# A change to a kernel

A Trainium2 kernel in raw Bass. Each change is traced through the code before it is run; then its result is given, and at the end why.

## The inputs

From the reference program:

~~~python
kernel_name = 'mk_hybrid_d2_jaxref_r8_49b8dd'
~~~

The reference program's inputs, by name, type and shape:

~~~text
L0_attn_a_x: float32 [4, 256, 256]
L0_attn_a_Wq: float32 [256, 256]
L0_attn_a_Wk: float32 [256, 256]
L0_attn_a_Wv: float32 [256, 256]
L0_attn_a_Wg: float32 [256, 256]
L0_attn_a_Wp: float32 [256, 256]
L0_attn_b_norm_scale: float32 [256]
L0_attn_b_conv_w: float32 [256, 1, 4]
L0_attn_b_conv_b: float32 [256]
L0_attn_b_in_proj_w: float32 [768, 256]
L0_attn_b_dt_bias: float32 [256]
L0_attn_b_head_mix: float32 [16, 16]
L0_attn_b_out_proj_w: float32 [256, 256]
L0_ffn_w_gate: float32 [256, 8]
L0_ffn_w1: float32 [8, 256, 512]
L0_ffn_w3: float32 [8, 256, 512]
L0_ffn_w2: float32 [8, 512, 256]
L1_attn_a_W_qkv: float32 [768, 256]
L1_attn_a_b_qkv: float32 [768]
L1_attn_a_W_out: float32 [256, 256]
L1_attn_a_b_out: float32 [256]
L1_attn_b_Wq: float32 [256, 2048]
L1_attn_b_Wk: float32 [256, 2048]
L1_attn_b_Wv: float32 [256, 2048]
L1_attn_b_Wa: float32 [256, 2048]
L1_attn_b_ba: float32 [2048]
L1_attn_b_Wb: float32 [256, 16]
L1_attn_b_bb: float32 [16]
L1_attn_b_Wg: float32 [256, 2048]
L1_attn_b_Wo: float32 [2048, 256]
L1_attn_b_qconv_w: float32 [2048, 4]
L1_attn_b_qconv_b: float32 [2048]
L1_attn_b_kconv_w: float32 [2048, 4]
L1_attn_b_kconv_b: float32 [2048]
L1_attn_b_vconv_w: float32 [2048, 4]
L1_attn_b_vconv_b: float32 [2048]
L1_attn_b_ln_g: float32 [128]
L1_attn_b_ln_b: float32 [128]
L1_ffn_w_ln1: float32 [256]
L1_ffn_wq: float32 [256, 256]
L1_ffn_bq: float32 [256]
L1_ffn_wk: float32 [256, 256]
L1_ffn_bk: float32 [256]
L1_ffn_wv: float32 [256, 256]
L1_ffn_bv: float32 [256]
L1_ffn_wo: float32 [256, 256]
L1_ffn_w_ln2: float32 [256]
L1_ffn_w_router: float32 [256, 8]
L1_ffn_w_gate_e: float32 [8, 256, 176]
L1_ffn_w_up_e: float32 [8, 256, 176]
L1_ffn_w_down_e: float32 [8, 176, 256]
L1_ffn_w_sh_gate: float32 [256, 704]
L1_ffn_w_sh_up: float32 [256, 704]
L1_ffn_w_sh_down: float32 [704, 256]
L1_ffn_w_sh_eg: float32 [256, 1]
~~~

## The kernel

This version passes the check below. Parts that the changes do not touch are left out, as marked.

~~~python
import numpy as np
import concourse.bass as bass
from concourse import mybir
from contextlib import ExitStack
FP32 = mybir.dt.float32
PART = mybir.dt.float32r
BF16 = mybir.dt.bfloat16
ALU = mybir.AluOpType
ACT = mybir.ActivationFunctionType
AX = mybir.AxisListType
P = 128
B, T, D = 4, 256, 256
# ... lines 13 to 15 left out
NB = 512
# ... lines 17 to 20 left out
class Chain:
    def __init__(self, engine, sem):
        self.engine, self.sem, self.count, self.base = engine, sem, 0, 0
    def then(self, instruction):
        self.count += 1
        instruction.then_inc(self.sem, 1)
        self.engine.wait_ge(self.sem, self.base + self.count)
class Core:
    def __init__(self, nc, ctx, args):
# ... lines 30 to 36 left out
        self.ident = sb("ident", [P, P])
        self.PS = ctx.enter_context(nc.psum_tensor("PS", [P, 8, NB], FP32))
# ... lines 39 to 41 left out
        self.core, self.nc, self.name = core, core.nc, name
# ... lines 43 to 57 left out
def setup(core):
    nc, s = core.nc, Stage(core, "setup")
    x_in, filled = s.sem("x_in"), s.sem("filled")
    with nc.Block() as block:
# ... lines 62 to 66 left out
        def _(pool):
            nc.gpsimd.memset(core.ident[:], 0.0).then_inc(filled, 1)
            pool.wait_ge(filled, 1)
            nc.gpsimd.affine_select(out=core.ident[:], in_=core.ident[:], compare_op=ALU.not_equal,
                                    fill=1.0, base=0, pattern=[[-1, P]],
# ... lines 72 to 83 left out
def norm(core, layer=True, rms_eps=None, weight=None):
    nc, X, XN, XT, PS = core.nc, core.X, core.XN, core.XT, core.PS
# ... lines 86 to 93 left out
    H = s.sb("H", [P, NT, D]) if rms_eps is not None else XN
    w_in, sumsq, rooted, scaled, turned, moved, chain_v = (s.sem(n) for n in (
        "w_in", "sumsq", "rooted", "scaled", "turned", "moved", "chain_v"))
    src = X if layer else XN
    with nc.Block() as block:
# ... lines 99 to 105 left out
        def _(dve):
            c = Chain(dve, chain_v)
# ... lines 108 to 127 left out
            else:
                c.then(last)
                c.then(nc.vector.tensor_tensor(rms[:], mv[:, :, 0], mv[:, :, 0], ALU.mult))
                nc.vector.tensor_tensor(rms[:], rms[:], mv[:, :, 1], ALU.add).then_inc(sumsq, 1)
# ... lines 132 to 163 left out
        def _(pe):
            pe.wait_ge(scaled, 1)
            for k in range(KD):
                for q in range(2):
                    for i in range(4):
                        last = nc.tensor.transpose(PS[:, 2 * k + q, i * P:(i + 1) * P],
                                                   H[:, 4 * q + i, k * P:(k + 1) * P], core.ident[:])
                    last.then_inc(turned, 1)
    s.end()
def linear_attention(core):
    nc, a, X, XT, PS = core.nc, core.a, core.X, core.XT, core.PS
# ... lines 175 to 185 left out
    with nc.Block() as block:
# ... lines 187 to 258 left out
        def _(pool):
            for b in range(B):
                pool.wait_ge(s_ev, b + 1)
                for j in range(2):
                    v = ST[:, b % 2, j, j * P:(j + 1) * P]
                    last = nc.gpsimd.affine_select(out=v, in_=v, compare_op=ALU.is_ge, fill=0.0, base=0,
# ... lines 265 to 267 left out
        def _(dve):
# ... lines 269 to 276 left out
            for i in range(NT):
                dve.wait_ge(y_mm, i + 1)
                nc.vector.tensor_tensor(X[:, i, :], PS[:, 4 + i % 4, 0:D], X[:, i, :],
                                        ALU.add).then_inc(y_ev, 1)
    s.end()
def top2(core, s, dve, c, p, weights, rank):
    nc = core.nc
    bc = lambda t: t[:].unsqueeze(2).broadcast_to([P, NT, E])
# ... lines 285 to 289 left out
    for r in range(2):
        c.then(nc.vector.tensor_reduce(m[:], src[:], AX.X, ALU.max))
        c.then(nc.vector.tensor_tensor(eq[:], src[:], bc(m), ALU.is_equal))
        c.then(nc.vector.tensor_tensor(eq[:], eq[:], rank[:].unsqueeze(1).broadcast_to([P, NT, E]), ALU.mult))
        c.then(nc.vector.tensor_reduce(m[:], eq[:], AX.X, ALU.max))
        c.then(nc.vector.tensor_tensor(oh[:, r], eq[:], bc(m), ALU.is_equal))
        if r == 0:
            c.then(nc.vector.scalar_tensor_tensor(rest[:], oh[:, 0], -2.0, src[:], ALU.mult, ALU.add))
            src = rest
    c.then(nc.vector.tensor_tensor(oh[:, 0], oh[:, 0], oh[:, 1], ALU.add))
    return nc.vector.tensor_tensor(weights, oh[:, 0], p[:], ALU.mult)
def moe(core, a="L0_ffn_"):
    nc, args, X, XT, PS = core.nc, core.a, core.X, core.XT, core.PS
    I = 512
# ... lines 304 to 326 left out
    g_in, r_mm, tanh_d, sub_d, exp_d, chain_v, route_d = (s.sem(n) for n in (
        "g_in", "r_mm", "tanh_d", "sub_d", "exp_d", "chain_v", "route_d"))
    w_in = [s.sem("w_in0"), s.sem("w_in1")]
    up_mm, silu_d, h_d, dn_mm, dn_d = (s.sem(n) for n in ("up_mm", "silu_d", "h_d", "dn_mm", "dn_d"))
    xh_d, xl_d, wh_d, wl_d, hh_d, hl_d = (s.sem(n) for n in ("xh_d", "xl_d", "wh_d", "wl_d", "hh_d", "hl_d"))
    G = NH * MI
    with nc.Block() as block:
# ... lines 334 to 350 left out
        def _(pe):
# ... lines 352 to 360 left out
            def expert(j, r, first):
                pe.wait_ge(wh_d, 2 * j + r + 1)
                pe.wait_ge(wl_d, 2 * j + r + 1)
                for n in range(NH):
                    for m in range(MI):
# ... lines 366 to 374 left out
                        last.then_inc(up_mm, 1)
# ... lines 376 to 393 left out
        def _(act):
# ... lines 395 to 409 left out
            def expert(j, r, first):
                for g in range(G):
                    act.wait_ge(up_mm, (2 * j + r) * G + g + 1)
# ... lines 413 to 450 left out
        def _(dve):
            c = Chain(dve, chain_v)
# ... lines 453 to 457 left out
            nc.vector.tensor_tensor(logit[:], logit[:], mx[:].unsqueeze(2).broadcast_to([P, NT, E]),
                                    ALU.subtract).then_inc(sub_d, 1)
            dve.wait_ge(exp_d, 1)
            c.then(nc.vector.tensor_reduce(mx[:], prob[:], AX.X, ALU.add))
            c.then(nc.vector.reciprocal(mx[:], mx[:]))
            c.then(nc.vector.tensor_tensor(prob[:], prob[:], mx[:].unsqueeze(2).broadcast_to([P, NT, E]), ALU.mult))
            c.then(top2(core, s, dve, c, prob, weight[:].rearrange("p e i -> p i e"), rank))
            def expert(j, r, first):
# ... lines 466 to 471 left out
                for i in range(NT):
                    dve.wait_ge(dn_mm, (2 * j + r) * NT + i + 1)
                    nc.vector.scalar_tensor_tensor(X[:, i, :], PS[:, 4 + i % 4, 0:D],
                                                   weight[:, bass.ds(2 * j + r, 1), i], X[:, i, :],
                                                   ALU.mult, ALU.add).then_inc(dn_d, 1)
# ... lines 477 to 482 left out
def conv_scan(core):
    nc, a, X, XN, XT, PS = core.nc, core.a, core.X, core.XN, core.XT, core.PS
# ... lines 485 to 488 left out
    C = T // CH
# ... lines 490 to 514 left out
    w_in, c_in, ready, conv_d, xc_d, mm, dt_ev, rot_v, rot_s, g_ev, sp1, dt_d, clip_d, exp_d, cexp, fin, mix_mm, mix_d, y_mm, y_ev, chain_v, chain_p, swap_d, res_d = (
        s.sem(n) for n in (
            "w_in", "c_in", "ready", "conv_d", "xc_d", "mm", "dt_ev", "rot_v", "rot_s", "g_ev", "sp1", "dt_d", "clip_d",
            "exp_d", "cexp", "fin", "mix_mm", "mix_d", "y_mm", "y_ev", "chain_v", "chain_p", "swap_d", "res_d"))
# ... lines 519 to 524 left out
    with nc.Block() as block:
# ... lines 526 to 539 left out
        def _(pool):
# ... lines 541 to 554 left out
            nc.gpsimd.tensor_tensor(X[:], X[:], XN[:], ALU.add).then_inc(res_d, 1)
        @block.vector
        def _(dve):
            c = Chain(dve, chain_v)
# ... lines 559 to 564 left out
            for tau in range(TAPS):
                for k in range(KD):
# ... lines 567 to 570 left out
                    else:
                        last = nc.vector.scalar_tensor_tensor(o, x, CW[:, k, tau:tau + 1], o, ALU.mult, ALU.add)
# ... lines 573 to 576 left out
            c.then(nc.vector.tensor_reduce(IM[:], core.ident[:].rearrange("p (h d) -> p d h", d=HD), AX.X, ALU.add))
            dve.wait_ge(w_in, 64)
            for k in range(KD):
                c.then(nc.vector.tensor_tensor(KM[:, k].rearrange("p (m d) -> p m d", d=HD),
                                               HM[:, k].unsqueeze(2).broadcast_to([P, HEADS, HD]),
                                               IM[:].unsqueeze(1).broadcast_to([P, HEADS, HD]), ALU.mult))
            trig = lambda q: TRIG[:, q].unsqueeze(1).broadcast_to([P, NB // T, T])
            two = lambda t: t.rearrange("p (b t) -> p b t", t=T)
            for g, (i, m, n) in enumerate(JOBS):
# ... lines 586 to 589 left out
                if i == 3:
# ... lines 591 to 594 left out
                    nc.vector.tensor_tensor(o, o, VS[:, r], ALU.add).then_inc(rot_s, 1)
            dve.wait_ge(sp1, 2)
            c.then(nc.vector.tensor_tensor(flat(DT), flat(A1), flat(A2), ALU.add))
            c.then(nc.vector.tensor_scalar(flat(DT), flat(DT), 1e-3, 2.0, ALU.max, ALU.min))
            c.then(nc.vector.tensor_tensor_scan(flat(A1), KEEP[:], flat(DT), 0.0, ALU.mult, ALU.add))
            c.then(nc.vector.tensor_scalar(flat(A1), flat(A1), 20.0, 0.0, ALU.min, ALU.max))
            nc.vector.tensor_tensor(chunks(A2), chunks(A1), chunks(A1)[:, :, 0:1].broadcast_to([P, ROWS * C, CH]),
# ... lines 602 to 606 left out
            c.then(nc.vector.tensor_tensor_scan(ck(0), KEEPC[:], ck(2), 0.0, ALU.mult, ALU.add))
            c.then(nc.vector.tensor_scalar(ck(0), ck(0), 80.0, 0.0, ALU.min, ALU.max))
            c.then(nc.vector.tensor_tensor(CK[:, 1], CK[:, 0], CK[:, 0, :, 0:1].broadcast_to([P, ROWS, C]), ALU.subtract))
# ... lines 610 to 612 left out
            c.then(nc.vector.tensor_tensor_scan(flat(CUM), KEEP[:], flat(VR), 0.0, ALU.mult, ALU.add))
# ... lines 614 to 619 left out
            c.then(nc.vector.tensor_tensor_scan(ck(7), KEEPC[:], ck(6), 0.0, ALU.mult, ALU.add))
            c.then(nc.vector.tensor_tensor(ck(7), ck(7), ck(4), ALU.mult))
            dve.wait_ge(exp_d, 3)
            c.then(nc.vector.tensor_tensor(chunks(A1), chunks(A1), ck(7).unsqueeze(2).broadcast_to([P, ROWS * C, CH]),
                                           ALU.mult))
            nc.vector.tensor_tensor(flat(VR), flat(VR), flat(A1), ALU.add).then_inc(fin, 1)
# ... lines 626 to 632 left out
            for i in range(NT):
                dve.wait_ge(y_mm, i + 1)
                nc.vector.tensor_tensor(X[:, i, :], PS[:, 4 + i % 4, 0:D], X[:, i, :],
                                        ALU.add).then_inc(y_ev, 1)
        @block.scalar
        def _(act):
# ... lines 639 to 643 left out
            for g, (i, m, n) in enumerate(JOBS[:TILES]):
                act.wait_ge(mm, g + 1)
                cols = slice(n * NB, (n + 1) * NB)
                nc.scalar.activation(A2[:, m, cols], PS[:, g % 4, :], ACT.Abs, bias=DB[:, m:m + 1])
                nc.scalar.activation(A1[:, m, cols], PS[:, g % 4, :], ACT.Relu, bias=DB[:, m:m + 1]).then_inc(dt_ev, 1)
# ... lines 649 to 701 left out
def softmax_attention(core, q, k, v, bq, bk, bv, wo, bo, rope, swapped, dst):
    nc, XT, PS = core.nc, core.XT, core.PS
# ... lines 704 to 726 left out
    w_in, b_in, consts, mm, ev, rot, km_d, v_mm, v_ev, s_mm, max_d, exp_d, t_mm, t_ev, o_mm, o_ev, ot_mm, ot_ev, y_mm, y_ev, chain_v, chain_p, swap_d, bo_d, rs_d = (
        s.sem(n) for n in (
            "w_in", "b_in", "consts", "mm", "ev", "rot", "km_d", "v_mm", "v_ev", "s_mm", "max_d", "exp_d", "t_mm", "t_ev",
            "o_mm", "o_ev", "ot_mm", "ot_ev", "y_mm", "y_ev", "chain_v", "chain_p", "swap_d", "bo_d", "rs_d"))
# ... lines 731 to 750 left out
    with nc.Block() as block:
        @block.sync
        def _(sp):
# ... lines 754 to 763 left out
            row = lambda t: t.rearrange("(o n) -> o n", o=1).broadcast_to([P, D])
# ... lines 765 to 770 left out
        def _(pool):
# ... lines 772 to 774 left out
            c.then(nc.gpsimd.tensor_copy(IB[:], core.ident[:]))
            c.then(nc.gpsimd.affine_select(out=LOW[:], in_=LOW[:], compare_op=ALU.is_ge, fill=-1e30, base=0,
# ... lines 777 to 787 left out
            if bo is not None:
                pool.wait_ge(b_in, B_IN)
                nc.gpsimd.tensor_tensor(dst[:], dst[:], BV[:, 1].unsqueeze(1).broadcast_to([P, NT, D]),
                                        ALU.add).then_inc(bo_d, 1)
# ... lines 792 to 798 left out
        def _(pe):
# ... lines 800 to 833 left out
            def turn(u):
# ... lines 835 to 837 left out
                for i in range(4):
                    last = nc.tensor.transpose(PS[:, 3 + u % 2, i * P:(i + 1) * P],
                                               PR[:, u % 4, i * P:(i + 1) * P], core.ident[:])
# ... lines 841 to 863 left out
            for kk in range(KD):
                for n in range(NH):
                    for i in range(4):
                        last = nc.tensor.transpose(PS[:, 2 * kk + n, i * P:(i + 1) * P],
                                                   ON[:, 4 * n + i].rearrange("p h d -> p (h d)")[:, kk * P:(kk + 1) * P],
                                                   core.ident[:])
# ... lines 870 to 902 left out
        def _(dve):
            c = Chain(dve, chain_v)
            c.then(nc.vector.tensor_reduce(HMASK[:], core.ident[:].rearrange("p (h d) -> p h d", d=HD), AX.X, ALU.add))
            nc.vector.tensor_scalar(HMASK[:], HMASK[:], float(HD) ** -0.5, None, ALU.mult).then_inc(km_d, 1)
            if rope is not None:
# ... lines 908 to 910 left out
                trig = lambda x: TRIG[:, x].unsqueeze(1).broadcast_to([P, NB // T, T])
                for g, (i, m, n, cp) in enumerate(JOBS):
                    dve.wait_ge(mm, g + 1)
                    o = QK[:, i, m, n * NB:(n + 1) * NB]
                    if cp == 0:
                        nc.vector.scalar_tensor_tensor(two(o), two(PS[:, g % 4, :]), BC[:, i, m:m + 1], trig(0),
                                                       ALU.add, ALU.mult).then_inc(ev, 1)
                    else:
                        r = g // 2 % 2
                        nc.vector.scalar_tensor_tensor(two(RS[:, r]), two(PS[:, g % 4, :]), BS[:, i, m:m + 1], trig(1),
                                                       ALU.add, ALU.mult).then_inc(ev, 1)
                        dve.wait_ge(ev, g + 1)
                        nc.vector.tensor_tensor(o, o, RS[:, r], ALU.add).then_inc(rot, 1)
            else:
                dve.wait_ge(b_in, B_IN)
            for i in range(NT):
                dve.wait_ge(v_mm, i + 1)
                nc.vector.tensor_tensor(V[:, i, :, 0:HD], PS[:, 4 + i % 4, 0:D].rearrange("p (h d) -> p h d", d=HD),
                                        BV[:, 0].rearrange("p (h d) -> p h d", d=HD), ALU.add).then_inc(v_ev, 1)
# ... lines 930 to 942 left out
            def normalise(i):
# ... lines 944 to 946 left out
                nc.vector.tensor_tensor(ON[:, i], o[:, :, 0:HD],
                                        REC[:, i % 2].unsqueeze(2).broadcast_to([P, HEADS, HD]),
# ... lines 949 to 970 left out
            for i in range(NT):
                dve.wait_ge(y_mm, i + 1)
                nc.vector.tensor_tensor(dst[:, i, :], PS[:, 4 + i % 4, 0:D], dst[:, i, :],
                                        ALU.add).then_inc(y_ev, 1)
    s.end()
def routed_ffn(core):
    nc, a, X, XN, XT, PS = core.nc, core.a, core.X, core.XN, core.XT, core.PS
    I, SH = 176, 704
# ... lines 979 to 1006 left out
    g_in, r_mm, log_d, sub_d, exp_d, chain_v, route_d, wt_mm, wt_d, wt_out, res_d = (s.sem(n) for n in (
        "g_in", "r_mm", "log_d", "sub_d", "exp_d", "chain_v", "route_d", "wt_mm", "wt_d", "wt_out", "res_d"))
# ... lines 1009 to 1013 left out
    up_mm, silu_d, su_d, h_d, dn_mm, yt_ev, y_mm = (s.sem(n) for n in (
        "up_mm", "silu_d", "su_d", "h_d", "dn_mm", "yt_ev", "y_mm"))
# ... lines 1016 to 1024 left out
    def arrived(engine, sems, count, m):
        if m in GROUPS:
            engine.wait_ge(sems[GROUPS.index(m)], count(GROUPS.index(m)))
# ... lines 1028 to 1040 left out
    with nc.Block() as block:
        @block.sync
        def _(sp):
# ... lines 1044 to 1053 left out
            sp.wait_ge(wt_d, 1)
# ... lines 1055 to 1057 left out
            for i in range(len(GROUPS) - 1):
                if i > 2:
                    load(i)
                for m, lo, hi, r in PIECES:
                    if GROUPS[i] <= m < GROUPS[i + 1]:
                        sp.dma_start(CB[lo:hi, m, :], scratch[r:r + 1].rearrange("o i p -> o (i p)")
                                     .broadcast_to([hi - lo, N])).then_inc(r_in[i], 16)
# ... lines 1065 to 1068 left out
        def _(pool):
# ... lines 1070 to 1084 left out
            nc.gpsimd.tensor_tensor(X[:], X[:], XN[:], ALU.add).then_inc(res_d, 1)
            tiles(pool, tile, 0)
        @block.tensor
        def _(pe):
# ... lines 1089 to 1095 left out
            nc.tensor.transpose(PS[0:NT * R, 6, 0:P], weight[:].rearrange("p i r -> p (i r)"),
                                core.ident[:]).then_inc(wt_mm, 1)
            pe.wait_ge(wt_d, 1)
            pe.wait_ge(xh_d, 1)
            pe.wait_ge(xl_d, 1)
            def up(m, r, first):
                pe.wait_ge(uh_d, m + 1)
                pe.wait_ge(ul_d, m + 1)
                for n in range(NH):
# ... lines 1105 to 1113 left out
                    last.then_inc(up_mm, 1)
# ... lines 1115 to 1137 left out
            for i in range(NT):
                pe.wait_ge(yt_ev, KD * (i // 4 + 1))
                for k in range(KD):
                    last = nc.tensor.transpose(PS[:, 4 + i // 2, (i % 2) * D + k * P:(i % 2) * D + (k + 1) * P],
                                               YT[:, k, i * P:(i + 1) * P], core.ident[:])
# ... lines 1143 to 1145 left out
        def _(act):
# ... lines 1147 to 1153 left out
            act.wait_ge(wt_mm, 1)
            nc.scalar.copy(WT[:], PS[0:NT * R, 6, 0:P]).then_inc(wt_d, 1)
            def up_weights(m, r):
                if isinstance(m, int):
                    arrived(act, w_in, lambda i: 16, m)
                    if m >= 2:
                        act.wait_ge(up_mm, NH * m - NH)
                else:
                    act.wait_ge(up_mm, NH * m - NH)
                nc.scalar.copy(UW[0][:, r], W[:, bass.ds(m, 1), 0:UP].rearrange("p o n -> p (o n)")).then_inc(uh_d, 1)
            def tile(m, r):
# ... lines 1165 to 1168 left out
                for n in range(NH):
                    act.wait_ge(up_mm, NH * m + n + 1)
# ... lines 1171 to 1190 left out
        def _(dve):
            c = Chain(dve, chain_v)
# ... lines 1193 to 1199 left out
            nc.vector.tensor_tensor(logit[:], logit[:], mx[:].unsqueeze(2).broadcast_to([P, NT, E]),
                                    ALU.subtract).then_inc(sub_d, 1)
            dve.wait_ge(exp_d, 1)
            c.then(nc.vector.tensor_reduce(mx[:], prob[:], AX.X, ALU.add))
            c.then(nc.vector.reciprocal(mx[:], mx[:]))
            c.then(nc.vector.tensor_tensor(prob[:], prob[:], mx[:].unsqueeze(2).broadcast_to([P, NT, E]), ALU.mult))
            top2(core, s, dve, c, prob, weight[:, :, 0:E], rank).then_inc(route_d, 1)
            def tile(m, r):
# ... lines 1208 to 1210 left out
                for n in range(NH):
                    cols = slice(n * NB, (n + 1) * NB)
                    dve.wait_ge(up_mm, NH * m + n + 1)
                    nc.vector.tensor_tensor(SU[:, n, :], PS[:, 5 + 2 * n, :], CB[:, bass.ds(m, 1), cols]
# ... lines 1215 to 1222 left out
            for i in range(NT):
                dve.wait_ge(y_mm, i // 2 + 1)
                nc.vector.tensor_tensor(X[:, i, :], PS[:, 4 + i // 2, (i % 2) * D:(i % 2 + 1) * D], X[:, i, :], ALU.add)
    s.end()
def delta_attention(core):
    nc, a, X, XN, XT, PS = core.nc, core.a, core.X, core.XN, core.XT, core.PS
    H, HD, TAPS = 16, 128, 4
    BT, OC, C = 64, 32, 8
    NBLK, NO, NI = T // BT, BT // OC, OC // C
    NC = NO * NI
    BH = H * B
    SB_ = 4
    NS = BH // SB_
    WIN = BT + TAPS - 1
    NW = BH * BT // NB
    NR = 4
    PAIRS = C * (C + 1) // 2
    tri = lambda s: sum(C - r for r in range(s))
# ... lines 1241 to 1243 left out
    KQ = sb("KQ", [P, 2, NO, BH, OC])
    V = sb("V", [P, BH, BT])
    A = sb("A", [P, BH, BT])
    S = sb("S", [P, BH, HD])
    F = sb("F", [P, BH, 2, OC])
    M = sb("M", [P, 2, 2, BH, PAIRS])
    DD = sb("DD", [P, BH, PAIRS])
    DC = sb("DC", [P, BH, C + 1])
    DF = sb("DF", [P, BH, C + 1])
    AJ = sb("AJ", [P, BH, NI])
    AO = sb("AO", [P, BH])
    PJ = sb("PJ", [P, BH])
    TR = sb("TR", [P, 3, NB])
# ... lines 1257 to 1265 left out
    DS = flat3(X[:]).rearrange("p (n j t) -> p n j t", n=BH, j=NI)
    GR = flat3(XN[:]).rearrange("p (o h w) -> p o h w", o=NO, h=H)
    W = flat3(XT[:]).rearrange("p (n t) -> p n t", n=BH)
    room = lambda r: M[:, r].rearrange("p q n w -> p (q n w)")
    WH = room(1)[:, 0:2048].rearrange("p (r i k n) -> p r i k n", r=2, i=4, k=KD)
    TMP = room(1)[:, 2048:2048 + 6 * B * BT].rearrange("p (r i b t) -> p r i b t", r=2, i=3, b=B)
    RT = room(0)[:, 0:BH * BT]
# ... lines 1273 to 1275 left out
    WO = F[:].rearrange("p n q t -> p (n q t)").rearrange("p (h n) -> p h n", h=H)
    GATE = lambda g: KQ[:, g // 4, 0].rearrange("p n t -> p (n t)")[:, (g % 4) * NB:(g % 4 + 1) * NB]
    VF, AF = (t[:].rearrange("p n t -> p (n t)") for t in (V, A))
    YB = TR[:, 0, :].rearrange("p (i d) -> p i d", i=2)
    spill = nc.dram_tensor(f"spill_{outer.tag}", (P, NT * D), FP32, kind="Internal").ap()
    ydram = nc.dram_tensor(f"y_{outer.tag}", (NBLK, 2, P, D), FP32, kind="Internal").ap()
    gdram = nc.dram_tensor(f"gram_{outer.tag}", (NO, NI, 2, H, B, PAIRS), FP32, kind="Internal").ap()
# ... lines 1283 to 1285 left out
    with nc.Block() as block:
        @block.sync
        def _(sp):
# ... lines 1289 to 1297 left out
            sp.dma_start(BB[:], a[pre + "bb"].rearrange("(o h) -> o h", o=1).broadcast_to([P, H])).then_inc(c_in, 16)
# ... lines 1299 to 1303 left out
        def _(pool):
# ... lines 1305 to 1308 left out
            nc.gpsimd.memset(DC[:], 1.0)
# ... lines 1310 to 1314 left out
            for o in range(T // OC):
                for k in range(KD):
                    last = nc.tensor.matmul(PS[:, 0, o * H:(o + 1) * H], XB[:, k, o], WB[:, k, :],
                                            start=(k == 0), stop=(k == KD - 1))
            last.then_inc(z_mm, 1)
        @block.scalar
        def _(act):
            act.wait_ge(bias_d, 1)
            nc.scalar.activation(NBETA[:], NBETA[:], ACT.Sigmoid).then_inc(beta_d, 1)
        @block.vector
        def _(dve):
            for k in range(KD):
                last = nc.vector.tensor_copy(XB[:, k].rearrange("p o (b t) -> p b o t", b=B),
                                             XT[:, k].rearrange("p (b o t) -> p b o t", b=B, t=OC))
            last.then_inc(perm_d, 1)
            for k in range(KD):
                nc.vector.tensor_copy(XP[:, k, :, TAPS - 1:], XT[:, k].rearrange("p (b t) -> p b t", b=B))
            nc.vector.tensor_scalar(CEN[:], core.ident[:], -1.0 / HD, None, ALU.add)
            dve.wait_ge(z_mm, 1)
            nc.vector.tensor_tensor(NBETA[:], PS[:, 0, 0:T // OC * H].rearrange("p (o h) -> p o h", h=H),
                                    BB[:].unsqueeze(1).broadcast_to([P, T // OC, H]), ALU.add).then_inc(bias_d, 1)
            dve.wait_ge(beta_d, 1)
            nc.vector.tensor_scalar(NBETA[:], NBETA[:], -1.0, None, ALU.mult)
    for sem in (c_in, z_mm, beta_d, bias_d, spilt, perm_d):
        nc.gpsimd.sem_clear(sem)
    nc.all_engine_barrier()
    def one_block(n):
# ... lines 1342 to 1358 stand in the diff
            @block.sync
            def _(sp):
                outs = a["L1_attn_b_outs"]
                for h in range(H):
                    if h >= 2:
                        sp.wait_ge(p_mm, 4 * (h - 1))
                    sp.dma_start(WH[:, h % 2].rearrange("p i k n -> p (i k n)"),
                                 a["L1_attn_b_heads"][h]).then_inc(wh_in[h % 2], 16)
                def scatter(o, jj):
                    for t in range(C):
                        at = jj * C + t
                        rows = GR[at::OC, o].rearrange("p h (q u) -> p q h u", q=2)
                        for q in range(2):
                            sp.dma_start(gdram[o, jj, q].rearrange("h b w -> b h w")[:, :, tri(t):tri(t) + C - t],
                                         rows[:, q, :, at:(jj + 1) * C],
                                         allow_slow_non_contiguous=True).then_inc(sc_out[o * NI + jj], 16)
                def spread(ci):
                    o, jj = ci // NI, ci % NI
                    sp.wait_ge(sc_out[ci], 16 * 2 * C)
                    if ci >= 2:
                        sp.wait_ge(q_d, ci - 1)
                    sp.dma_start(room(ci % 2), gdram[o, jj].rearrange("q h b w -> (q h b w)")
                                 .rearrange("(o n) -> o n", o=1).broadcast_to([P, 2 * BH * PAIRS])).then_inc(m_in[ci % 2], 16)
                sp.wait_ge(gr_d, 2)
                scatter(0, 0)
                sp.wait_ge(p_mm, 4 * H)
                sp.wait_ge(act_d, 3 * H)
                spread(0)
                scatter(0, 1)
                spread(1)
                scatter(0, 2)
                scatter(0, 3)
                sp.wait_ge(gr_d, 4)
                for ci in range(2, NC):
                    if ci < NI + 2:
                        scatter(1, ci - 2)
                    spread(ci)
                    if ci >= NI:
                        j = ci - NI
                        sp.wait_ge(rest_mm, NI - 1)
# ... lines 1399 to 1405 stand in the diff
                sp.wait_ge(y_out, 16)
                for r in range(2):
                    sp.wait_ge(wh_in[r], 16 * H // 2)
                    sp.wait_ge(m_in[r], 16 * NC // 2)
                sp.wait_ge(wg_in, 64)
                sp.wait_ge(wo_in, 16)
            @block.gpsimd
            def _(pool):
                c = Chain(pool, chain_p)
                def decays(o):
                    av = A[:, :, o * OC:(o + 1) * OC].rearrange("p n (j t) -> p n j t", t=C)
                    if o:
                        pool.wait_ge(w_d, o * NI)
                        pool.wait_ge(sdec_d, o)
                    c.then(nc.gpsimd.memset(DS[:, :, :, C - 1:C], 1.0))
                    for t in reversed(range(C - 1)):
                        c.then(nc.gpsimd.tensor_tensor(DS[:, :, :, t], DS[:, :, :, t + 1], av[:, :, :, t + 1], ALU.mult))
                    c.then(nc.gpsimd.tensor_tensor(AJ[:], DS[:, :, :, 0], av[:, :, :, 0], ALU.mult))
                    c.then(nc.gpsimd.tensor_tensor(AO[:], AJ[:, :, 0], AJ[:, :, 1], ALU.mult))
                    for i in range(2, NI):
                        last = nc.gpsimd.tensor_tensor(AO[:], AO[:], AJ[:, :, i], ALU.mult)
                        if i < NI - 1:
                            c.then(last)
                    last.then_inc(ds_d, 1)
                def prepare(ci):
                    o, jj = ci // NI, ci % NI
# ... lines 1432 to 1435 left out
                    for t in range(C - 1, 0, -1):
                        last = nc.gpsimd.tensor_tensor(DD[:, :, tri(t - 1) + 1:tri(t)], DD[:, :, tri(t):tri(t + 1)],
                                                       step(t).broadcast_to([P, BH, C - t]), ALU.mult)
# ... lines 1439 to 1443 left out
                    q = M[:, ci % 2, 1]
                    if ci:
                        pool.wait_ge(base_d, ci)
                    c.then(nc.gpsimd.tensor_tensor(DC[:, :, 1:], DD[:, :, 0:C], step(0).broadcast_to([P, BH, C]), ALU.mult))
                    decay = DC
                    if jj:
# ... lines 1450 to 1453 left out
                        c.then(nc.gpsimd.tensor_tensor(DF[:], DC[:], p.unsqueeze(2).broadcast_to([P, BH, C + 1]), ALU.mult))
# ... lines 1455 to 1458 left out
                    cols = slice(jj * C, (jj + 1) * C)
                    for i in range(2):
                        c.then(nc.gpsimd.tensor_tensor(F[:, :, i, cols], F[:, :, i, cols], decay[:, :, i:i + C], ALU.mult))
                    nc.gpsimd.tensor_tensor(F[:, :, 0, cols], F[:, :, 0, cols], V[:, :, at:at + C], ALU.subtract).then_inc(fp_d, 1)
# ... lines 1463 to 1470 left out
                for ci in range(NC):
                    o, jj = ci // NI, ci % NI
                    if jj:
                        pool.wait_ge(wt_mm, NR * ci)
                        r = W[:, :, 0:jj * C]
                        nc.gpsimd.tensor_tensor(r, r, AJ[:, :, jj:jj + 1].broadcast_to([P, BH, jj * C]),
                                                ALU.mult).then_inc(wdec_d, 1)
                        pool.wait_ge(wdec_d, rests(o, jj))
                    if ci + 1 < NC:
                        prepare(ci + 1)
            @block.tensor
            def _(pe):
# ... lines 1483 to 1507 left out
                def state_t(o, g):
                    if g >= 2:
                        pe.wait_ge(st_da if g % 2 else st_dv, NS // 2 * o + g // 2)
                    for i in range(SB_):
                        last = nc.tensor.transpose(PS[:, 6 + g % 2, i * P:(i + 1) * P], S[:, SB_ * g + i, :], core.ident[:])
                    last.then_inc(st_mm, 1)
                def columns(o, g):
# ... lines 1515 to 1517 left out
                    for i in range(SB_):
                        last = nc.tensor.matmul(PS[:, 5 * (g % 2), i * 2 * OC:(i + 1) * 2 * OC].rearrange("p (q t) -> p q t", q=2),
                                                TR[:, g % 3, i * P:(i + 1) * P], KQ[:, :, o, SB_ * g + i, :], start=True, stop=True)
                    last.then_inc(f_mm, 1)
                def key_rows(o, r):
                    if r >= 2:
                        pe.wait_ge(kr_d, NR * o + r - 1)
                    for i in range(4):
                        h = 4 * r + i
                        last = nc.tensor.transpose(PS[:, 6 + r % 2, i * P:(i + 1) * P],
                                                   KQ[:, 0, o, B * h:B * (h + 1), :], core.ident[:])
                    last.then_inc(kt_mm, 1)
                def turn(ci, r):
                    if r >= 2:
                        pe.wait_ge(wt_d, NR * ci + r - 1)
                    for i in range(4):
                        h = 4 * r + i
                        last = nc.tensor.transpose(PS[:, 6 + r % 2, i * P:(i + 1) * P], W[:, B * h:B * (h + 1), :], core.ident[:])
                    last.then_inc(wt_mm, 1)
                def rest(o, jj):
                    ci = o * NI + jj
                    pe.wait_ge(base_d, ci)
                    for h in range(H):
                        if h % 4 == 0:
                            pe.wait_ge(wt_d, NR * (ci - 1) + h // 4 + 1)
                        for b in range(B):
                            rows = slice(OC * b, OC * b + jj * C)
                            last = nc.tensor.matmul(
                                PS[:, 1 + b, h * 2 * C:(h + 1) * 2 * C].rearrange("p (q t) -> p q t", q=2),
                                WT(o)[rows, h, :],
                                GR[rows, o, h].rearrange("p (q t) -> p q t", q=2)[:, :, jj * C:(jj + 1) * C],
                                start=True, stop=True)
                    last.then_inc(rest_mm, 1)
                def update(o, r):
                    pe.wait_ge(wt_d, NR * (NI * (o + 1) - 1) + r + 1)
                    if r == 0:
                        pe.wait_ge(base_d, NI * (o + 1))
                    else:
                        pe.wait_ge(sadd_d, NR * o + r)
                    for i in range(4):
                        h = 4 * r + i
                        for b in range(B):
                            rows = slice(OC * b, OC * (b + 1))
# ... lines 1561 to 1566 stand in the diff
                        pe.wait_ge(gate_d, h - 1)
                    for k in range(KD):
                        last = nc.tensor.matmul(PS[:, 6 + h % 2, 0:B * BT], WG[:, h % 4, k * P:(k + 1) * P],
                                                XP[:, k, :, bass.ds(n * BT + TAPS - 1, BT)],
                                                start=(k == 0), stop=(k == KD - 1))
                    last.then_inc(gate_mm, 1)
                for h in range(H):
                    head(h)
                pe.wait_ge(act_d, 3 * H)
                pe.wait_ge(raw_d, H)
                pe.wait_ge(k_d, H)
                gram(0)
                for g in range(NS + 1):
                    if g < NS:
                        state_t(0, g)
                    if g >= 1:
                        columns(0, g - 1)
                gram(1)
                for o in range(NO):
                    for r in range(NR):
                        if r == 0:
                            pe.wait_ge(f_d, NS * (o + 1))
                        key_rows(o, r)
                    pe.wait_ge(kr_d, NR * (o + 1))
                    for jj in range(NI):
                        ci = o * NI + jj
                        if o:
                            for h in range(4 * jj, 4 * jj + 4):
                                gate(h)
                            pe.wait_ge(gate_d, 4 * jj + 4)
                        pe.wait_ge(w_d, ci + 1)
                        if jj:
                            pe.wait_ge(wdec_d, rests(o, jj))
                        for r in range(NR):
# ... lines 1601 to 1609 stand in the diff
                                if r == 1:
                                    pe.wait_ge(q_d, NI * (o + 1))
                                    pe.wait_ge(o_d, NI * (o + 1))
                                for g in range(4 * r - 4, 4 * r):
                                    state_t(o + 1, g)
                                    if g >= 1:
# ... lines 1616 to 1622 stand in the diff
                        pe.wait_ge(o_d, NC)
                    if g >= 2:
                        pe.wait_ge(norm_d, g - 1)
                    nc.tensor.matmul(PS[:, 6 + g % 2, :], CEN[:], VF[:, g * NB:(g + 1) * NB], start=True,
                                     stop=True).then_inc(cen_mm, 1)
                def variance(g):
                    pe.wait_ge(sq_d, g + 1)
                    if g >= 2:
                        pe.wait_ge(var_d, g - 1)
                    nc.tensor.matmul(PS[:, 5 * (g % 2), :], ONES[:], AF[:, g * NB:(g + 1) * NB], start=True,
                                     stop=True).then_inc(var_mm, 1)
                def project(h):
                    pe.wait_ge(out_d, h // 2 + 1)
                    if h == 0:
                        pe.wait_ge(wo_in, 16)
                        pe.wait_ge(sadd_d, NR * NO)
                    for i in range(2):
                        last = nc.tensor.matmul(PS[:, 1 + i, 0:D], VF[:, h * B * BT + i * P:h * B * BT + (i + 1) * P],
                                                WO[:, h, :], start=(h == 0), stop=(h == H - 1))
                    last.then_inc(yo_mm, 1)
                for g in range(NW + 2):
                    if g < NW:
                        centre(g)
                    if 1 <= g < NW + 1:
                        variance(g - 1)
                    if g >= 2:
                        project(2 * (g - 2))
                        project(2 * (g - 2) + 1)
            @block.scalar
            def _(act):
# ... lines 1653 to 1679 left out
                def state_copy(o, g):
# ... lines 1681 to 1683 left out
                    nc.scalar.copy(TR[:, g % 3, :], PS[:, 6 + g % 2, :]).then_inc(st_da, 1)
                def f_copy(o, g):
                    act.wait_ge(f_mm, NS * o + g + 1)
                    nc.scalar.copy(F[:, SB_ * g:SB_ * (g + 1)].rearrange("p n q t -> p (n q t)"),
# ... lines 1688 to 1694 left out
                def key_rows(o, r):
                    act.wait_ge(kt_mm, NR * o + r + 1)
# ... lines 1697 to 1701 left out
                def turn(ci, r):
                    act.wait_ge(wt_mm, NR * ci + r + 1)
                    nc.scalar.copy(WT(ci // NI)[:, 4 * r:4 * r + 4, :].rearrange("p h v -> p (h v)"),
                                   PS[:, 6 + r % 2, :]).then_inc(wt_d, 1)
                cuts = [0, 0, 21, 42, BH]
                states(0)
                for o in range(NO):
                    for r in range(NR):
                        key_rows(o, r)
                    act.wait_ge(ds_d, o + 1)
                    for jj in range(NI):
                        ci = o * NI + jj
# ... lines 1714 to 1720 left out
                        if jj == NI - 1:
                            last.then_inc(sdec_d, 1)
                        for r in range(NR):
                            turn(ci, r)
                        act.wait_ge(q_d, ci + 1)
                        nc.scalar.copy(V[:, :, o * OC + jj * C:o * OC + (jj + 1) * C],
                                       PS[:, 5, :].rearrange("p (n t) -> p n t", t=C)).then_inc(o_d, 1)
                    if o + 1 < NO:
                        states(o + 1)
                def square(g):
                    act.wait_ge(cen_mm, g + 1)
                    if g == 0:
                        act.wait_ge(fp_d, NC)
# ... lines 1734 to 1743 left out
                act.wait_ge(yo_mm, H)
                for i in range(2):
                    nc.scalar.copy(YB[:, i], PS[:, 1 + i, 0:D]).then_inc(y_d, 1)
            @block.vector
            def _(dve):
                c = Chain(dve, chain_v)
                def head(h):
                    r = h % 2
                    win = lambda bank: PS[:, bank, 0:B * WIN].rearrange("p (b t) -> p b t", b=B)
                    for tau in range(TAPS - 1):
                        for i in range(3):
                            if tau == 0:
                                dve.wait_ge(tap0, 3 * h + i + 1)
                            else:
                                dve.wait_ge(tap_c, 6 * h + 3 * (tau - 1) + i + 1)
                            nc.vector.scalar_tensor_tensor(TMP[:, r, i], win(4 * r + i)[:, :, tau:tau + BT],
                                                           CW[:, i, h, tau:tau + 1], TMP[:, r, i], ALU.mult,
                                                           ALU.add).then_inc(conv_d if tau == TAPS - 2 else tap_c, 1)
                def gram_rows(o, i):
                    dve.wait_ge(gr_mm, 2 * o + i + 1)
                    beta = NBETA[:, bass.ds(NO * n + o, 1), 8 * i:8 * i + 8].rearrange("p o h -> p (o h)")
                    nc.vector.tensor_tensor(GR[:, o, 8 * i:8 * i + 8], PS[:, 1 + 2 * o + i, :].rearrange("p (h w) -> p h w", h=8),
                                            beta.unsqueeze(2).broadcast_to([P, 8, 2 * OC]), ALU.mult).then_inc(gr_d, 1)
                def state_copy(o, g):
                    dve.wait_ge(st_mm, NS * o + g + 1)
                    if g >= 3:
# ... lines 1770 to 1784 stand in the diff
                    k = M[:, ci % 2, 0]
                    nc.vector.tensor_tensor(k[:, :, 1:], k[:, :, 1:], DD[:, :, 0:PAIRS - 1], ALU.mult).then_inc(mk_d, 1)
                def chunk(o, jj):
                    ci = o * NI + jj
                    k, q = M[:, ci % 2, 0], M[:, ci % 2, 1]
                    key_decays(ci)
# ... lines 1791 to 1832 stand in the diff
                gram_rows(0, 1)
                for g in range(0, NS, 2):
                    state_copy(0, g)
                gram_rows(1, 0)
                gram_rows(1, 1)
                for o in range(NO):
                    for jj in range(NI):
                        chunk(o, jj)
                    dve.wait_ge(sdec_d, o + 1)
                    for r in range(NR + 1):
                        if r < NR:
                            dve.wait_ge(up_mm, NR * o + r + 1)
                            x = S[:, 16 * r:16 * (r + 1), :].rearrange("p (h b) k -> p b h k", b=B)
                            nc.vector.tensor_tensor(x, x, PS[:, 1:1 + B, :].rearrange("p b (h k) -> p b h k", k=HD),
                                                    ALU.add).then_inc(sadd_d, 1)
                        if o + 1 < NO and r >= 1:
                            state_copy(o + 1, 4 * r - 4)
                            state_copy(o + 1, 4 * r - 2)
                for g in range(NW):
                    x = slice(g * NB, (g + 1) * NB)
                    dve.wait_ge(var_d, g + 1)
                    c.then(nc.vector.reciprocal(RT[:, x], RT[:, x]))
                    nc.vector.scalar_tensor_tensor(VF[:, x], PS[:, 6 + g % 2, :], LN[:, 0:1], RT[:, x], ALU.mult,
                                                   ALU.mult).then_inc(norm_d, 1)
                    dve.wait_ge(norm_d, g + 1)
                    if g == 0:
                        dve.wait_ge(gate_d, H)
                    nc.vector.scalar_tensor_tensor(VF[:, x], VF[:, x], LN[:, 1:2], GATE(g), ALU.add,
# ... lines 1861 to 1868 left out
    with nc.Block() as block:
# ... lines 1870 to 1879 left out
        def _(dve):
            dve.wait_ge(x_in, 16)
            dve.wait_ge(y_in, 16 * NBLK)
            nc.vector.tensor_tensor(X[:], X[:], XN[:], ALU.add).then_inc(sum_d, 1)
# ... lines 1884 to 1887 left out
        core = Core(nc, ctx, args)
# ... lines 1889 to 1919 left out
def trig_table(base, head=16):
    inv = (np.float32(1.0) / np.float32(base) ** (np.arange(0, head, 2, dtype=np.float32) / np.float32(head)))
# ... lines 1922 to 1963 left out
~~~

## The check

Each version is built for the chip and then run in the instruction-level simulator with its race detector on. The run must end, and the outputs must be finite and agree with the reference within bounds. A version can fail by a data race, a semaphore race, a deadlock, NaN or inf, wrong values, a read of memory that it has not written, or a refusal by the build. The simulator fills memory that was never written with NaN and refuses most reads of bytes that still belong to an earlier tile.

## Change 1, to the kernel above

~~~diff
--- before.py
+++ after.py
@@ -1342,17 +1342,18 @@
         s = Stage(core, "block")
         names = ["p_mm", "tap0", "tap_c", "conv_d", "act_d", "raw_d", "a_d", "k_d", "gr_mm", "gr_d",
                  "st_mm", "st_dv", "st_da", "f_mm", "f_d", "ds_d", "dd_d", "mk_d", "mq_d", "fp_d", "wdec_d", "kt_mm", "kr_d",
-                 "w_d", "base_d", "q_d", "o_d", "wt_mm", "wt_d", "rest_mm", "up_mm", "sdec_d", "sadd_d",
+                 "w_d", "base_d", "q_d", "tq_d", "o_d", "wt_mm", "wt_d", "rest_mm", "up_mm", "sdec_d", "sadd_d",
                  "gate_mm", "gate_d", "cen_mm", "sq_d", "var_mm", "var_d", "norm_d", "out_d", "yo_mm", "y_d", "y_out",
                  "wg_in", "wo_in", "chain_v", "chain_p"]
         (p_mm, tap0, tap_c, conv_d, act_d, raw_d, a_d, k_d, gr_mm, gr_d,
          st_mm, st_dv, st_da, f_mm, f_d, ds_d, dd_d, mk_d, mq_d, fp_d, wdec_d, kt_mm, kr_d,
-         w_d, base_d, q_d, o_d, wt_mm, wt_d, rest_mm, up_mm, sdec_d, sadd_d,
+         w_d, base_d, q_d, tq_d, o_d, wt_mm, wt_d, rest_mm, up_mm, sdec_d, sadd_d,
          gate_mm, gate_d, cen_mm, sq_d, var_mm, var_d, norm_d, out_d, yo_mm, y_d, y_out,
          wg_in, wo_in, chain_v, chain_p) = (s.sem(x) for x in names)
         wh_in = [s.sem("wh_in0"), s.sem("wh_in1")]
         m_in = [s.sem("m_in0"), s.sem("m_in1")]
         sc_out = [s.sem(f"sc_out{j}") for j in range(NC)]
+        QB = TR[:, 1, :].rearrange("p (n t) -> p n t", t=C)
         by_b = lambda t: t.rearrange("p (h b) w -> p b h w", b=B)
         rests = lambda o, jj: (NI - 1) * o + jj
         with nc.Block() as block:
@@ -1399,7 +1400,7 @@
                         if j:
                             sp.wait_ge(gate_mm, 4 * j)
                         sp.dma_start(WG[:], outs[4 * j:4 * j + 4, :, 0:KD * P].rearrange("h p n -> p h n")).then_inc(wg_in, 16)
-                sp.wait_ge(base_d, NC)
+                sp.wait_ge(q_d, NC)
                 sp.dma_start(WO, outs[:, :, KD * P:].rearrange("h p n -> p h n")).then_inc(wo_in, 16)
                 sp.wait_ge(y_d, 2)
                 sp.dma_start(ydram[bass.ds(n, 1)].rearrange("o i p d -> p (o i) d"), YB).then_inc(y_out, 16)
@@ -1561,6 +1562,22 @@
                             last = nc.tensor.matmul(PS[:, 1 + b, i * P:(i + 1) * P], WT(o)[rows, h, :], KR(o)[rows, h, :],
                                                     start=True, stop=True)
                     last.then_inc(up_mm, 1)
+                def queries(ci):
+                    o, jj = ci // NI, ci % NI
+                    out = PS[:, 5, :].rearrange("p (n t) -> p n t", t=C)
+                    q = M[:, ci % 2, 1]
+                    if ci:
+                        pe.wait_ge(o_d, ci)
+                    pe.wait_ge(fp_d, ci + 1)
+                    nc.tensor.matmul(out, core.ident[:], F[:, :, 1, jj * C:(jj + 1) * C], start=True, stop=False)
+                    if jj:
+                        pe.wait_ge(base_d, ci + 1)
+                        nc.tensor.matmul(out, core.ident[:], QB, start=False, stop=False)
+                    for t in range(C):
+                        pe.wait_ge(tq_d, C * ci + t + 1)
+                        last = nc.tensor.matmul(out[:, :, t:], core.ident[:], q[:, :, tri(t):tri(t + 1)],
+                                                start=False, stop=(t == C - 1))
+                    last.then_inc(q_d, 1)
                 def gate(h):
                     pe.wait_ge(wg_in, 16 * (h // 4 + 1))
                     if h >= 2:
@@ -1601,9 +1618,12 @@
                             turn(ci, r)
                         if jj + 1 < NI:
                             rest(o, jj + 1)
+                            queries(ci)
+                    update(o, 0)
+                    queries(NI * o + NI - 1)
                     if o + 1 < NO:
                         for r in range(NR + 1):
-                            if r < NR:
+                            if 0 < r < NR:
                                 update(o, r)
                             if r >= 1:
                                 pe.wait_ge(sadd_d, NR * o + r)
@@ -1616,7 +1636,7 @@
                                         columns(o + 1, g - 1)
                         columns(o + 1, NS - 1)
                     else:
-                        for r in range(NR):
+                        for r in range(1, NR):
                             update(o, r)
                 def centre(g):
                     if g == 0:
@@ -1770,15 +1790,15 @@
                         dve.wait_ge(f_mm, NS * o + g - 2)
                     nc.vector.tensor_copy(TR[:, g % 3, :], PS[:, 6 + g % 2, :]).then_inc(st_dv, 1)
                 lanes = lambda t: t.rearrange("p (n t) -> p n t", t=C)
-                FK, FQ = lanes(PS[:, 0, :]), lanes(PS[:, 5, :])
+                FK = lanes(PS[:, 0, :])
                 group = lambda q: PS[:, 1:1 + B, 0:2 * C * H].rearrange("p b (h q t) -> p b h q t", q=2, t=C)[:, :, :, q, :]
-                part = lambda r, w: TR[:, r, 0:BH * w].rearrange("p (n w) -> p n w", w=w)
-                def base(o, jj, q, out):
+                part = lambda w: TR[:, 0, 0:BH * w].rearrange("p (n w) -> p n w", w=w)
+                def base(o, jj):
                     cols = slice(jj * C, (jj + 1) * C)
                     if jj == 0:
-                        return nc.vector.tensor_copy(out, F[:, :, q, cols])
-                    c.then(nc.vector.tensor_tensor(by_b(out), group(q), by_b(DC[:, :, q:q + C]), ALU.mult))
-                    return nc.vector.tensor_tensor(out, out, F[:, :, q, cols], ALU.add)
+                        return nc.vector.tensor_copy(FK, F[:, :, 0, cols])
+                    c.then(nc.vector.tensor_tensor(by_b(FK), group(0), by_b(DC[:, :, 0:C]), ALU.mult))
+                    return nc.vector.tensor_tensor(FK, FK, F[:, :, 0, cols], ALU.add)
                 def key_decays(ci):
                     dve.wait_ge(dd_d, ci + 1)
                     dve.wait_ge(m_in[ci % 2], 16 * (ci // 2 + 1))
@@ -1791,42 +1811,28 @@
                     dve.wait_ge(fp_d, ci + 1)
                     if jj:
                         dve.wait_ge(rest_mm, rests(o, jj))
-                    c.then(base(o, jj, 0, FK))
+                    c.then(base(o, jj))
                     dve.wait_ge(mk_d, ci + 1)
                     for t in range(C - 1):
                         w = C - 1 - t
-                        c.then(nc.vector.tensor_tensor(part(0, w), k[:, :, tri(t) + 1:tri(t + 1)],
+                        c.then(nc.vector.tensor_tensor(part(w), k[:, :, tri(t) + 1:tri(t + 1)],
                                                        FK[:, :, t:t + 1].broadcast_to([P, BH, w]), ALU.mult))
-                        c.then(nc.vector.tensor_tensor(FK[:, :, t + 1:], FK[:, :, t + 1:], part(0, w), ALU.add))
+                        c.then(nc.vector.tensor_tensor(FK[:, :, t + 1:], FK[:, :, t + 1:], part(w), ALU.add))
                     dve.wait_ge(ds_d, o + 1)
                     if ci:
                         dve.wait_ge(wt_mm, NR * ci)
                     nc.vector.tensor_tensor(W[:, :, jj * C:(jj + 1) * C], FK, DS[:, :, jj, :], ALU.mult).then_inc(w_d, 1)
                     if ci:
-                        dve.wait_ge(o_d, ci)
-                    last = base(o, jj, 1, FQ)
-                    last.then_inc(base_d, 1)
+                        dve.wait_ge(q_d, ci)
+                    if jj:
+                        nc.vector.tensor_tensor(by_b(QB), group(1), by_b(DC[:, :, 1:]), ALU.mult).then_inc(base_d, 1)
+                    else:
+                        nc.vector.memset(QB[:, 0:1, 0:1], 0.0).then_inc(base_d, 1)
                     dve.wait_ge(mq_d, ci + 1)
-                    start = c.count
-                    for t in range(C + 1):
-                        if t < C:
-                            if t >= 3:
-                                dve.wait_ge(chain_v, start + 2 * t - 3)
-                            nc.vector.tensor_tensor(part(t % 3, C - t), q[:, :, tri(t):tri(t + 1)],
-                                                    FK[:, :, t:t + 1].broadcast_to([P, BH, C - t]), ALU.mult).then_inc(chain_v, 1)
-                        if t:
-                            u = t - 1
-                            if u == 0:
-                                dve.wait_ge(base_d, ci + 1)
-                            dve.wait_ge(chain_v, start + 2 * u + 1)
-                            last = nc.vector.tensor_tensor(FQ[:, :, u:], FQ[:, :, u:], part(u % 3, C - u), ALU.add)
-                            if u < C - 1:
-                                last.then_inc(chain_v, 1)
-                            else:
-                                last.then_inc(q_d, 1)
-                    c.count = start + 2 * C - 1
-                    dve.wait_ge(chain_v, c.count)
-                    dve.wait_ge(q_d, ci + 1)
+                    for t in range(C):
+                        x = q[:, :, tri(t):tri(t + 1)]
+                        nc.vector.tensor_tensor(x, x, FK[:, :, t:t + 1].broadcast_to([P, BH, C - t]), ALU.mult).then_inc(tq_d, 1)
+                    dve.wait_ge(tq_d, C * (ci + 1))
                 for h in range(H):
                     head(h)
                 gram_rows(0, 0)
~~~

### Trace

1. The diff in order.
 - Names: `tq_d` is added to both lists in the same position, and `QB = TR[:, 1, :]` becomes a [P, 64, 8] view.
 - SP: the `WO` load (which aliases `F`) waits `q_d` NC in place of `base_d` NC.
 - PE: the new `queries(ci)` accumulates bank 5 from `F`, `QB` and `M[:, ci % 2, 1]`, and increments `q_d`.
 - PE order: `queries(ci)` follows `rest(o, jj + 1)`. `update(o, 0)` and the last `queries` move ahead of the `r` loops, which now skip r=0.
 - DVE helpers: `FQ` goes, `part` uses only TR slot 0, and `base` handles keys only.
 - DVE `chunk`: the query base becomes a product into `QB` (or a one-element memset), and the accumulate loop becomes eight in-place products counted on `tq_d`.

2. Arithmetic. The old result was F (queries) + group(1)·DC[1:] + Σ_t q_t·FK_t over columns t and up. The new PE group adds `F[:, :, 1, jj*C:...]`, then `QB` when jj>0, then `out[:, :, t:] += q[:, :, tri(t):tri(t+1)]`, each through the identity. tri(0)=0, tri(1)=8, tri(4)=26, tri(7)=35, tri(8)=36, so the widths are 8, 7, …, 4 at t=4, …, 1, which match `out[:, :, t:]`. `DC[:, :, 1:]` has width 8, as the old `DC[:, :, 1:9]` had. `by_b(QB)` and `group(1)` are both [p, b, h, t] = [128, 4, 16, 8]. The sum is unchanged.

3. Are the operands legal? The first matmul is 64×8 = 512 fp32 columns, which is exactly one bank. `PS` is fp32. The matmul `CEN[:]` by `VF` is already a 128-row by 512-column one. The later moving operands are 64×(8−t) with partitions in dim 0. On DVE, `x` is in SBUF and `FK` in PSUM, so there is one PSUM tensor input, which the Trainium skill's PSUM page allows. The `QB` product likewise has one PSUM input (`group(1)`). The memset target is SBUF.

4. Written bits in bank 5. The start matmul addresses all 512 columns on all quadrants, so every bit is set before the additions, and the shrinking outputs add only where set. Does another `start=True` reach bank 5 inside the group? Inside `queries` PE issues nothing else. `columns` (banks 0/5) and `variance` (0/5) come in other places on the queue, while `rest` and `update` use 1–4 and transposes and gates use 6–7. The last matmul has stop only on `out[:, :, 7:]`; the skill says `last_mm` behaves as a flag of 0, so the narrower stop changes no data.

5. Bank 5 ownership. `queries(0)` has no `o_d` wait, but PE has passed `f_d` NS before `key_rows`, so the copies out of `columns` are done. For ci=1, `o_d` ≥ 1 means ACT's V copy has read the bank. For ci=4, `o_d` ≥ 4 applies, and `f_d` 2·NS was also waited for. ACT reads after `q_d` ci+1, attached to the last matmul. Before `columns(1, ·)` PE waits `o_d` 4, and `centre(0)` waits `o_d` 8 before any variance. No collision follows.

6. Bank 0 (`FK`). Earlier `q_d` meant DVE had finished with bank 0. Now `q_d` ci+1 comes after `tq_d` C·ci+8, so after all eight reads of `FK`. `columns(1, 0)` on bank 0 follows PE's wait on `q_d` 4, and `variance` follows all eight `queries` in PE order. The next chunk's `FK` write follows DVE's own `tq_d` C·(ci+1) wait. Closed.

7. `QB`. It is written by DVE after `q_d` ≥ ci, so after `queries(ci-1)` read it; PE reads it after `base_d` ci+1. At jj=0 the memset has no PE reader. Is TR slot 1 still a state copy then? For ci=0 DVE waited on `fp_d` 1, but pool's waits inside `prepare` are left out; the printed FK path needs `F` complete and already reads `F` on that signal. In the other direction, `state_copy(1, 1)` or `state_copy(1, 4)` overwrites slot 1 only after `st_mm`, incremented by transposes that PE issues after `queries(3)`; the tensor-engine page states that matmuls complete in program order. `YB` is slot 0 only.

8. `F`. Formerly pool's `base_d` wait in `prepare(ci + 1)` also covered the query read; now PE can read columns of jj while pool scales columns of jj+1. Are these bytes shared? Chunk 0 uses t 0–7, chunk 1 uses t 8–15 in each 32-wide row: disjoint. PE waits `fp_d` ci+1, the last pool write of its columns. At the half boundary `f_copy(1, g)` waits `f_mm`, from PE work after `queries(3)`. The `WO` load waits `q_d` 8, after the last `F` matmul. This was the widened overlap, and it closes on disjoint columns.

9. `M` reuse. `spread(ci)` waits `q_d` ci−1: for ci=2, `queries(0)` is done; for ci=7, `queries(5)`. `queries` reads the last of that room's q part, and its `tq_d` wait places DVE's products and the earlier k reads before it. `RT` in room 0 comes after variance work, later on PE than all queries.

10. `DC` and banks 1–4. At jj=0 neither is read for queries, so the memset's `base_d` loses nothing; FK chaining finished earlier on DVE. At jj>0 `base_d` is on the last reader of both `DC` and `group(1)`. Pool's `DC` write, `rest(o, jj+1)` and `update(o, 0)` wait on it.

11. Semaphores. `q_d` is now incremented only by PE and `tq_d` only by DVE, in sequence. Middle trip ci=3: products bring `tq_d` to 25…32, and PE waits 25…32. The removed manual count (`start + 2 * C - 1`) goes with its raw `chain_v` increments; the remaining `c.then` counts stay aligned.

12. Deadlock? DVE chunk 1 publishes `w_d` 2, then waits `q_d` 1. PE `queries(0)` comes before PE's `w_d` 2 wait and needs `fp_d` 1, `tq_d` 1–8, all from chunk 0. `rest(0, 1)` ahead of it needs `base_d` 1 and `wt_d` 1–4, from ACT's turns of ci=0, which ACT does before waiting `q_d` 1. Middle, ci=4 gates: WG follows `spread(4)`, `q_d` 3, given by `queries(2)`. For ci=7, `spread(7)` needs `q_d` 6 from `queries(5)`, before PE's gates 12–15.

13. Half end. `update(0, 0)` needs `wt_d` 16 and `base_d` 4; `base_d` 4 needs `q_d` 3, already issued. `queries(3)` then needs `o_d` 3, `fp_d` 4 and `tq_d` 32, none waiting on update. DVE's `sadd` waits `up_mm` 1 afterwards. The r=0 trip is now empty, r=1 waits `sadd_d` 1, and no update is doubled. For o=1, `update(1, 0)` is followed by `queries(7)` and `range(1, NR)`. No cycle.

14. Weighing. No printed line leaves a conflict or a cycle. The riskiest new access is PE's `QB`/`F` read next to DVE and pool; `dve.wait_ge(q_d, ci)` and the disjoint columns close it. Remaining doubt is in omitted pool lines and in the partial-width stop. The forecast is a pass.

Verdict before the run: it passes the check (chance of passing: 86 in 100).

### Result

The version passed the check. It also gave the right result on a Trainium2 chip.

## Why change 1 passed

A near version failed with a data race:

~~~text
RaceCondition: Single-core race (core 0)
READ(F_delta17) without proper synchronization with prior op WRITE(F_delta17) that updates stage_sem46 to 16, but this READ only waited on stage_sem46 >= 0. The prior op is SDMA packets on HWDGE queue of SP (qSPDynamicHW) engines 0,1,2,3,4,5,6,7,8,9,10,11,12,13,14,15 (#291 on engine 0).
Prior Instruction I-9427 :  SP DMACopy wait:S[stage_sem24]>=8 out=[dt.float32@F_delta17_set:[[4096, 128], [256, 16], [1, 256]]] in=[dt.float32@in_L1_attn_b_outs_set+256:[[512, 128], [65536, 16], [1, 256]]] queue=qSPDynamicHW mode=Copy oob_is_err=True cce_op=AluOpType.bypass single_packet=False ant_dge_precooked=True  update:S[stage_sem46]+=16
[cut]
~~~

From that version to this one:

~~~diff
--- before.py
+++ after.py
@@ -1401,5 +1401,5 @@
                             sp.wait_ge(gate_mm, 4 * j)
                         sp.dma_start(WG[:], outs[4 * j:4 * j + 4, :, 0:KD * P].rearrange("h p n -> p h n")).then_inc(wg_in, 16)
-                sp.wait_ge(base_d, NC)
+                sp.wait_ge(q_d, NC)
                 sp.dma_start(WO, outs[:, :, KD * P:].rearrange("h p n -> p h n")).then_inc(wo_in, 16)
                 sp.wait_ge(y_d, 2)
~~~

The change moves the last read of `F`'s query half from DVE to PE. Before, `base(o, jj, 1, FQ)` read `F` on DVE and that instruction incremented `base_d`, so `sp.wait_ge(base_d, NC)` covered it. Now `base_d` comes from the product into `QB` or, at jj=0, from the memset, neither of which touches `F`, while PE reads `F[:, :, 1, jj * C:(jj + 1) * C]` inside `queries`.

`WO` is a view of `F`, so the load `sp.dma_start(WO, ...)` overwrites it. The line that keeps this right is `sp.wait_ge(q_d, NC)`: `q_d` sits on the last matmul of each `queries`, and the Trainium skill's tensor-engine page states that matmuls complete in program order, so a count of 8 covers all eight reads of `F`.

The near version differs only in that line, with `base_d`. Its message names the prior write as the SP DMACopy into `F_delta17`, fed from `L1_attn_b_outs` after a wait of 8, and a read of `F_delta17` that waited on `stage_sem46 >= 0`, so nothing ordered it after the load. The reading instruction is cut; likely it is the first matmul of `queries(7)`, which may still be pending when `base_d` reaches 8.

The trace in hindsight. The forecast was right. Step 8 decided it: "The `WO` load waits `q_d` 8, after the last `F` matmul." The near version's run confirms that this wait is needed. Step 14 put the riskiest access at `QB`/`F` beside DVE and pool rather than at `WO`, though step 8 had already covered that line.

Step 7's order holds: PE issues every `state_t(1, ...)` from r=1 on, after `queries(3)`, whether ACT or DVE makes the copy; ACT's own wait in `state_copy` is among the left-out lines. Step 13 has one false number: `update(0, 0)` waits `wt_d` NR * (NI - 1) + 1 = 13, not 16. Its argument still holds, since the turns of ci=3 come earlier on PE and ACT copies them before it waits `q_d` 4.

Step 7 rests on left-out waits in `prepare`; the pass settles that doubt and the doubt about the partial stop, in the simulator and in that chip run.

To carry over. When a read moves to another engine, check each wait that guarded reuse of that buffer, aliases such as `WO` included, and confirm that its semaphore is still incremented by or after the moved read.
